# A change to a kernel

A Trainium2 kernel in raw Bass. Each change is traced through the code before it is run; then its result is given, and at the end why.

## The inputs

From the reference program:

~~~python
kernel_name = 'mk_adj_resnorm_d2_adj_512_d1fbb5'
_drawn_inputs = setup_inputs
def setup_inputs(seed: int = 0):
    np.random.seed(seed)
    _w = jnp.asarray
    def _rec_inputs():
        import jax
        import jax.numpy as jnp
        _gk = jax.random.key(seed)
        x = -0.0005207 + 1.001 * jax.random.normal(jax.random.fold_in(_gk, 1), (16, 1024, 512), jnp.float32)
        _a = jax.random.bernoulli(jax.random.fold_in(_gk, 2), 0.015625, (16, 1024, 1024))
        adj = _a.astype(jnp.int32)
        return x, adj
    x, adj = _rec_inputs()
    def _L0_gnn_setup():
        import jax, jax.numpy as jnp
        import numpy as np
        NEG_INF = -1e+30
        NEG_SLOPE = 0.2
        key = jax.random.key(seed)
        k1, k2, k3, k4, k5 = jax.random.split(key, 5)
        B, N, D, H = (2, 2048, 512, 8)
        k = D // H
        return {'x': jax.random.normal(k1, (B, N, D), dtype=jnp.float32), 'A': jax.random.randint(k2, (B, N, N), 0, 2, dtype=jnp.int32), 'W_proj': jax.random.normal(k3, (D, D), dtype=jnp.float32) * (1.0 / np.sqrt(D)), 'W_att': jax.random.normal(k4, (H, 2 * k), dtype=jnp.float32) * (1.0 / np.sqrt(2 * k)), 'b_att': jax.random.normal(k5, (H,), dtype=jnp.float32) * 0.01}
    _L0_gnn_all = _L0_gnn_setup()
    _L0_gnn_in = {k: v for k, v in _L0_gnn_all.items() if k in ('W_proj', 'W_att', 'b_att', )}
    del _L0_gnn_all
    def _L1_gnn_setup():
        import jax, jax.numpy as jnp
        import numpy as np
        NEG_INF = -9000000000000000.0
        ALPHA = 0.2
        key = jax.random.key(seed)
        k1, k2, k3, k4, k5 = jax.random.split(key, 5)
        B, N, F_in, F_out, H = (4, 2048, 512, 64, 8)
        x = jax.random.normal(k1, (B, N, F_in), dtype=jnp.float32)
        adj = jax.random.randint(k2, (B, N, N), 0, 2, dtype=jnp.int32)
        W = jax.random.normal(k3, (H, F_in, F_out), dtype=jnp.float32) * (1.0 / np.sqrt(F_in))
        a1 = jax.random.normal(k4, (H, F_out), dtype=jnp.float32) * (1.0 / np.sqrt(2 * F_out))
        a2 = jax.random.normal(k5, (H, F_out), dtype=jnp.float32) * (1.0 / np.sqrt(2 * F_out))
        return {'x': x, 'adj': adj, 'W': W, 'a1': a1, 'a2': a2}
    _L1_gnn_all = _L1_gnn_setup()
    _L1_gnn_in = {k: v for k, v in _L1_gnn_all.items() if k in ('W', 'a1', 'a2', )}
    del _L1_gnn_all
    return {
        "x": x,
        "adj": adj,
        "L0_gnn_W_proj": _L0_gnn_in["W_proj"],
        "L0_gnn_W_att": _L0_gnn_in["W_att"],
        "L0_gnn_b_att": _L0_gnn_in["b_att"],
        "L1_gnn_W": _L1_gnn_in["W"],
        "L1_gnn_a1": _L1_gnn_in["a1"],
        "L1_gnn_a2": _L1_gnn_in["a2"],
    }
def setup_inputs(seed=0):
    import zlib
    import numpy as np
    out = dict(_drawn_inputs(seed))
    spreads = {}
    factors = {'L0_gnn_b_att': 64.0}
    for name, (base, spread) in spreads.items():
        noise = np.random.default_rng([zlib.crc32(name.encode()), seed]).standard_normal(out[name].shape)
        drawn = base * np.exp(spread * noise) if base else spread * noise
        out[name] = jnp.asarray(drawn.astype(out[name].dtype))
    for name, factor in factors.items():
        out[name] = (out[name] * factor).astype(out[name].dtype)
    return out
~~~

## The kernel

This version passes the check below. Parts that the changes do not touch are left out, as marked.

~~~python
import numpy as np
import concourse.bass as bass
from concourse import mybir
from contextlib import ExitStack
fp32 = mybir.dt.float32
bf16 = mybir.dt.bfloat16
fp8 = mybir.dt.float8e4
int32 = mybir.dt.int32
ALU = mybir.AluOpType
ACT = mybir.ActivationFunctionType
AX = mybir.AxisListType
P = 128
B, N, D = 16, 1024, 512
H, K = 8, 64
T = N // P
F = D // P
KD = K + 1
PARTS = 3
W3 = PARTS * KD
UNITS = 2 * B
SLOPE = 0.2
EPS = 1e-5
EDGE = 2.0 ** -6
SIGN_TO_EDGE = 4
CHUNK = 2
NCHUNK = T // CHUNK
PAIR = 2
PAIRS = T // PAIR
ACCS = 4
assert H * K == D
def gat_two_layers(nc, x, adj, W0, att0, b0, W1, a1, a2, ident_in, select_in, out):
    ctx = ExitStack()
    with ctx:
        def sb(name, shape, dt):
            return ctx.enter_context(nc.sbuf_tensor(name, shape, dt))
        def pb(name, shape, dt):
            return ctx.enter_context(nc.psum_tensor(name, shape, dt))
        def sem(name):
            return ctx.enter_context(nc.semaphore(name))
        ident = sb("ident", [P, P], fp32)
        ident_b = sb("ident_b", [P, P], bf16)
        ones = sb("ones", [P, P], fp32)
        select = sb("select", [P, H, P], bf16)
        weight = [sb(f"weight{l}", [P, F, D], fp32) for l in range(2)]
        score_w = [sb(f"score_w{l}", [P, F, 2 * H], fp32) for l in range(2)]
        score_b = sb("score_b", [P, 2, 2 * H], fp32)
        half_neg = sb("half_neg", [P, PAIR], fp32)
        xs = [sb(f"xs{p}", [P, T, D], fp32) for p in range(2)]
        mask = [sb(f"mask{p}", [P, T, N], fp8) for p in range(2)]
        adj_rows = sb("adj_rows", [P, 2, N], bf16)
        xT = sb("xT", [P, 2, F, P], fp32)
        h_ones = [sb(f"h_ones{q}", [P, T, H, KD], fp32) for q in range(2)]
        sd = [sb(f"sd{q}", [P, T, 2 * H], fp32) for q in range(2)]
        sT = [sb(f"sT{q}", [P, N], bf16) for q in range(2)]
        s_parts = sb("s_parts", [P, T, P], bf16)
# ... lines 56 to 68 left out
        y_parts = [sb(f"y_parts{k}", [P, 2, T, PARTS, KD], bf16) for k in range(2)]
        sums = [sb(f"sums{k}", [P, T, 2, KD], fp32) for k in range(2)]
        den = [sb(f"den{k}", [P, 3, T], fp32) for k in range(2)]
        o = sb("o", [P, T, D], fp32)
        stats = sb("stats", [P, T, 6], fp32)
        mv = sb("mv", [P, T, 2], fp32)
        rstd = sb("rstd", [P, T], fp32)
        shift = sb("shift", [P, T], fp32)
        staged = sb("staged", [P, 2, 2, D], fp32)
        s_ps = pb("s_ps", [P, N], fp32)
        acc = [pb(f"acc{k}", [P, 512], fp32) for k in range(ACCS)]
        misc = pb("misc", [P, 512], fp32)
        misc_b = misc[:, :].bitcast(bf16).rearrange("p (t n) -> p t n", t=T)
        wide = pb("wide", [P, 512], fp32)
        const_in = sem("const_in")
        w_in = sem("w_in")
        att_in = sem("att_in")
        x_in = [[sem(f"x_in{p}{k}") for k in range(PAIRS)] for p in range(2)]
        adj_in = [sem(f"adj_in{k}") for k in range(2)]
        out_stored = [sem(f"out_stored{k}") for k in range(2)]
        setup_dve = sem("setup_dve")
# ... lines 90 to 92 left out
        attended = sem("attended")
        xT_ps = sem("xT_ps")
        h_ps = sem("h_ps")
        sd_ps = sem("sd_ps")
        mask_ps = sem("mask_ps")
        guard_ps = sem("guard_ps")
        sT_ps = sem("sT_ps")
        mean_ps = sem("mean_ps")
        signed = sem("signed")
        xT_copied = sem("xT_copied")
        h_copied = sem("h_copied")
        exps = sem("exps")
        mean_copied = sem("mean_copied")
        rounded = sem("rounded")
# ... lines 107 to 109 left out
        edges = sem("edges")
        rest = sem("rest")
        middle = sem("middle")
        sd_copied = sem("sd_copied")
        mask_copied = sem("mask_copied")
        guard = sem("guard")
        sT_made = sem("sT_made")
        sT_copied = sem("sT_copied")
        dens = sem("dens")
        residual = sem("residual")
# ... lines 120 to 122 left out
        combined = sem("combined")
        summed = sem("summed")
        rstds = sem("rstds")
        GUARD = 6
        def wait(eng, s, value):
            if not isinstance(value, int) or value > 0:
                eng.wait_ge(s, value)
        def stand_apart(eng):
            eng.sem_inc(passed, 1)
        def phases(eng, phase):
            phase(-1, 3)
            phase(0, 0)
            loops = B // 2 - 1
            with eng.Fori(0, loops) as i:
                for phi in (1, 2, 3):
                    phase(i, phi)
                phase(i + 1, 0)
            for phi in (1, 2, 3):
                phase(loops, phi)
            phase(loops + 1, 0)
        def parts_of(pair, phi):
            if not isinstance(pair, int):
                return True, True, True
            u = 4 * pair + phi
            return 0 <= u < UNITS, u + 1 < UNITS, u - 1 >= 0
        def next_phase(pair, phi):
            return (pair, phi + 1) if phi < 3 else (pair + 1, 0)
        def prev_phase(pair, phi):
            return (pair, phi - 1) if phi > 0 else (pair - 1, 3)
# ... lines 152 to 155 left out
        MASK_AT = [(0, 3), (2, 2), (3, 2), (3, 7), (4, 3), (4, 7), (5, 5), (6, 7)]
        TURN_AT = [(2, 5), (3, 0), (3, 3), (3, 6), (4, 1), (4, 4), (5, 0), (5, 3)]
        PROJECT_AT = [(2, 7), (3, 2), (3, 5), (3, 7), (4, 3), (4, 6), (5, 2), (5, 5)]
        def job(places, h, it):
            return places.index((h, it)) if (h, it) in places else None
        def heads_ahead(pair, phi, h):
            attn, prep, _ = parts_of(pair, phi)
            if h < H - 1:
                return (pair, phi, h + 1) if attn else None
            return (*next_phase(pair, phi), 0) if prep else None
        def head_behind(pair, phi, h):
            attn, _, ends = parts_of(pair, phi)
            if h > 0:
                return (pair, phi, h - 1) if attn else None
            return (*prev_phase(pair, phi), H - 1) if ends else None
        def unit(pair, phi):
            return 4 * pair + phi
        block = ctx.enter_context(nc.Block())
        @block.sync
        def _(sp):
            sp.dma_start(ident[:, :], ident_in).then_inc(const_in, 16)
            sp.dma_start(select[:, :, :].bitcast(mybir.dt.uint16), select_in).then_inc(const_in, 16)
            sp.dma_start(weight[0][:, :, :], W0.rearrange("(k p) o -> p k o", p=P)).then_inc(w_in, 16)
            for k in range(F):
                sp.dma_start(weight[1][:, k, :].rearrange("p (h o) -> p h o", h=H),
                             W1[:, k * P:(k + 1) * P, :].rearrange("h p o -> p h o")).then_inc(w_in, 16)
            for n, v in enumerate((att0[:, 0:K], att0[:, K:2 * K], a1, a2)):
                sp.dma_start(o[:, n, :].rearrange("p (h o) -> p h o", h=H),
                             v.rearrange("(a h) o -> a h o", a=1).to_broadcast([P, H, K])).then_inc(att_in, 16)
            sp.dma_start(score_b[:, 0, 0:H], b0.rearrange("(a h) -> a h", a=1).to_broadcast([P, H]))\
              .then_inc(att_in, 16)
            def load_x(g, p, k):
                tiles = slice(k * PAIR, (k + 1) * PAIR)
                src = x[bass.ds(g, 1)].rearrange("a (t p) d -> p (a t) d", p=P)
                sp.dma_start(xs[p][:, tiles, :], src[:, tiles, :]).then_inc(x_in[p][k], 16)
            for k in range(PAIRS):
                load_x(0, 0, k)
            def phase(pair, phi):
                attn, prep, ends = parts_of(pair, phi)
                done = T * unit(*prev_phase(pair, phi))
                g = graph_of(*prev_phase(pair, phi))
                final = ends and phi in (0, 3)
                for k in range(PAIRS):
                    if final:
                        wait(sp, applied, done + 2 * (k + 1))
                        dst = out[bass.ds(g, 1)].rearrange("a (t p) d -> p (a t) d", p=P)
                        sp.dma_start(dst[:, 2 * k:2 * k + 2, :], staged[:, k % 2, :, :])\
                          .then_inc(out_stored[k % 2], 16)
                    if prep and attn and phi in (0, 3):
                        load_x(mask_graph(pair, phi), (phi + 1) % 2, k)
# ... lines 206 to 209 left out
        def _(pool):
# ... lines 211 to 219 left out
            def scale_head(pair, phi, h):
                u, q = unit(pair, phi), phi % 2
                g = H * u + h
                if h == 0:
                    pool.wait_ge(exps, u + 1)
                    pool.wait_ge(h_copied, T * (u + 1))
                for k in range(2):
                    wait(pool, rest, 3 * g - 1 + k)
                    factor = uvpq[q][:, 2 + k, :, h:h + 1].to_broadcast([P, T, KD])
                    nc.gpsimd.tensor_tensor(y[:, k], h_ones[q][:, :, h, :], factor, ALU.mult).then_inc(scaled, 1)
            def rest_of_v(pair, phi, h):
                g = H * unit(pair, phi) + h
                pool.wait_ge(rounded, 2 * g + 1)
                nc.gpsimd.tensor_tensor(y[:, 0], y[:, 0], y_parts[h % 2][:, 0, :, 0, :], ALU.subtract)\
                  .then_inc(rest_v, 1)
            def combine_sums(pair, phi, h):
                u, q = unit(pair, phi), phi % 2
                g = H * u + h
                s = sums[h % 2]
                pool.wait_ge(acc_read, T * (g + 1))
                for k in range(2):
                    factor = uvpq[q][:, k, :, h:h + 1].to_broadcast([P, T, KD])
                    nc.gpsimd.tensor_tensor(s[:, :, k, :], s[:, :, k, :], factor, ALU.mult).then_inc(combined, 1)
                pool.wait_ge(combined, 6 * g + 2)
                nc.gpsimd.tensor_tensor(s[:, :, 0, :], s[:, :, 0, :], s[:, :, 1, :], ALU.add).then_inc(combined, 1)
            def divide_sums(pair, phi, h):
                u, q = unit(pair, phi), phi % 2
                g = H * u + h
                s, r = sums[h % 2], den[h % 2]
                o_h, fill = o[:, :, h * K:(h + 1) * K], s[:, :, 1, 0:K]
                pool.wait_ge(dens, 3 * g + 3)
                if h == 0:
                    wait(pool, residual, T * u)
                    pool.wait_ge(mean_copied, u + 1)
                nc.gpsimd.tensor_tensor(fill, r[:, 0:1, :].rearrange("p a t -> p t a").to_broadcast([P, T, K]),
                                        h_mean[q][:, h:h + 1, :].to_broadcast([P, T, K]), ALU.mult)\
# ... lines 256 to 261 left out
            def rstd_pair(pair, phi, k):
                n = PAIRS * unit(pair, phi) + k
                tiles = slice(k * PAIR, (k + 1) * PAIR)
                pool.wait_ge(normed, 2 * PAIR * (n + 1))
                stand_apart(pool)
                nc.gpsimd.tensor_scalar(rstd[:, tiles], mv[:, tiles, 1], EPS, None, ALU.add).then_inc(rstds, 1)
                nc.gpsimd.tensor_scalar(shift[:, tiles], mv[:, tiles, 0], -1.0, None, ALU.mult).then_inc(rstds, 1)
                pool.wait_ge(rstds, 4 * n + 1)
                nc.gpsimd.tensor_tensor(rstd[:, tiles], rstd[:, tiles], half_neg[:, :], ALU.pow).then_inc(rstds, 1)
                pool.wait_ge(rstds, 4 * n + 3)
                nc.gpsimd.tensor_tensor(shift[:, tiles], shift[:, tiles], rstd[:, tiles], ALU.mult).then_inc(rstds, 1)
# ... lines 273 to 284 left out
            def phase(pair, phi):
                attn, prep, ends = parts_of(pair, phi)
                if phi == 1 and not (isinstance(pair, int) and pair == B // 2 - 1):
                    pool.wait_ge(mask_ps, T * (2 * pair + 2))
                    for it in range(2):
                        load_adj(2 * pair + 2, it)
                for h in range(H):
                    ahead, behind = heads_ahead(pair, phi, h), head_behind(pair, phi, h)
                    norm = prev_phase(pair, phi) if ends and h in (2, 3) else None
                    if ahead:
                        scale_head(*ahead)
                    if norm and h == 2:
                        rstd_pair(*norm, 0)
                    if behind:
                        combine_sums(*behind)
                    if ahead:
                        rest_of_v(*ahead)
                    if norm and h == 3:
                        rstd_pair(*norm, 2)
                    if behind:
                        divide_sums(*behind)
                    if norm:
                        rstd_pair(*norm, 1 if h == 2 else 3)
                    for it in range(T):
                        if prep and job(PROJECT_AT, h, it) is not None:
                            sum_tile(*next_phase(pair, phi), job(PROJECT_AT, h, it))
                        t = job(MASK_AT, h, it)
                        if prep and phi in (0, 3) and t is not None and (t < T - 2 or phi == 3):
                            g = mask_graph(pair, phi)
                            pool.wait_ge(mask_ps, T * g + t + 1)
                            load_adj(g if t < T - 2 else g + 1, (t + 2) % T)
            phases(pool, phase)
        @block.scalar
        def _(act):
            def sign_tile(pair, phi, h, t):
                u, q = unit(pair, phi), phi % 2
                g = H * u + h
                if t == 0:
                    act.wait_ge(s_rows, g + 1)
                    act.wait_ge(sd_copied, T * (u + 1))
                    wait(act, attended, T * (g - 1))
                    stand_apart(act)
                nc.scalar.activation(neg[h % 2][:, t, :], s_ps[:, :], ACT.Sign,
# ... lines 328 to 332 left out
            def copy_xT(pair, phi, t):
                n = T * unit(pair, phi) + t
                act.wait_ge(xT_ps, n + 1)
                wait(act, sd_ps, n - 1)
                nc.scalar.activation(xT[:, t % 2], misc[:, :].rearrange("p (k n) -> p k n", k=F), ACT.Copy)\
                  .then_inc(xT_copied, 1)
            def copy_h(pair, phi, t):
                act.wait_ge(h_ps, T * unit(pair, phi) + t + 1)
                nc.scalar.activation(h_ones[phi % 2][:, t, :, 0:K], wide[:, :].rearrange("p (h o) -> p h o", h=H),
                                     ACT.Copy).then_inc(h_copied, 1)
            def apply_tile(pair, phi, t):
                u, p = unit(pair, phi), phi % 2
                k = t // PAIR
# ... lines 346 to 351 left out
                  .then_inc(applied, 1)
            SIGNS = {0: (0, 1), 1: (2,), 2: (3,), 3: (4,), 4: (5,), 5: (6,), 6: (7,)}
            HIGH = {1: 0, 2: 1}
            APPLY = {(2, 3): 0, (3, 0): 1, (3, 5): 2, (4, 0): 3}
            def phase(pair, phi):
                _, prep, ends = parts_of(pair, phi)
                nxt = next_phase(pair, phi)
                for h in range(H):
                    ahead = heads_ahead(pair, phi, h)
                    for it in range(T):
                        if h == 6 and it == 5 and prep:
                            act.wait_ge(guard, GUARD * (unit(*nxt) + 1))
                            nc.scalar.activation(uvpq[nxt[1] % 2][:, :, :, :], args[:, :, :, :], ACT.Exp)\
                              .then_inc(exps, 1)
                        if ahead:
                            for t in SIGNS.get(it, ()):
                                sign_tile(*ahead, t)
                            if it in HIGH:
                                high_part(*ahead, HIGH[it])
                        if ends and (h, it) in APPLY:
                            for k in range(PAIR):
                                apply_tile(*prev_phase(pair, phi), PAIR * APPLY[h, it] + k)
                        if prep and job(TURN_AT, h, it) is not None:
                            copy_xT(*nxt, job(TURN_AT, h, it))
                        if prep and job(PROJECT_AT, h, it) is not None:
                            copy_h(*nxt, job(PROJECT_AT, h, it))
                    if h == 7 and prep:
                        act.wait_ge(mean_ps, unit(*nxt) + 1)
                        nc.scalar.activation(h_mean[nxt[1] % 2][:, :, :],
                                             wide[:, :].rearrange("p (h o) -> p h o", h=H), ACT.Copy,
                                             scale=1.0 / N).then_inc(mean_copied, 1)
# ... lines 383 to 385 left out
        def _(dve):
            chain = [0]
            def link(ins):
                chain[0] += 1
                ins.then_inc(setup_dve, 1)
                dve.wait_ge(setup_dve, chain[0])
# ... lines 392 to 394 left out
            nc.vector.memset(d_max[:, :], 0.0)
            nc.vector.memset(s_parts[:, :, :], 0.0)
            link(nc.vector.memset(score_b[:, 1, :], 0.0))
            link(nc.vector.memset(score_b[:, 0, H:2 * H], 0.0))
            dve.wait_ge(const_in, 32)
            link(nc.vector.tensor_copy(ident_b[:, :], ident[:, :]))
            dve.wait_ge(w_in, 16 * (1 + F))
            dve.wait_ge(att_in, 16 * 5)
            for l in range(2):
                for n in range(2):
                    vec = o[:, 2 * l + n, :].rearrange("p (a c) -> p a c", a=1).to_broadcast([P, F, D])
                    tmp = o[:, 4:4 + F, :]
                    link(nc.vector.tensor_tensor(tmp, weight[l][:, :, :], vec, ALU.mult))
                    link(nc.vector.tensor_reduce(score_w[l][:, :, n * H:(n + 1) * H],
                                                 tmp.rearrange("p k (h o) -> p k h o", h=H), AX.X, ALU.add))
            def read_acc(pair, phi, h, it):
                g = H * unit(pair, phi) + h
                dve.wait_ge(attended, T * g + it + 1)
                if it == 0:
                    wait(dve, combined, 6 * (g - 1))
                nc.vector.tensor_reduce(sums[h % 2][:, it],
                                        acc[it % ACCS][:, 0:2 * W3].rearrange("p (k s c) -> p k c s", k=2, s=PARTS),
                                        AX.X, ALU.add).then_inc(acc_read, 1)
# ... lines 418 to 445 left out
            def denominators(pair, phi, h):
                g = H * unit(pair, phi) + h
                s, r = sums[h % 2], den[h % 2]
                dve.wait_ge(combined, 6 * g + 3)
                nc.vector.tensor_scalar(r[:, 0, :], s[:, :, 0, K], 0.0, None, ALU.is_equal).then_inc(dens, 1)
                dve.wait_ge(dens, 3 * g + 1)
                nc.vector.tensor_tensor(r[:, 1, :], s[:, :, 0, K], r[:, 0, :], ALU.add).then_inc(dens, 1)
                dve.wait_ge(dens, 3 * g + 2)
                nc.vector.reciprocal(r[:, 2, :], r[:, 1, :]).then_inc(dens, 1)
            def add_residual(pair, phi, t):
                u, p = unit(pair, phi), phi % 2
                if t == 0:
                    dve.wait_ge(combined, 6 * H * (u + 1))
                if phi < 2:
                    nc.vector.scalar_tensor_tensor(xs[p][:, t, :], o[:, t, :], 0.0, xs[p][:, t, :], ALU.max, ALU.add)\
                      .then_inc(residual, 1)
                else:
                    nc.vector.tensor_tensor(xs[p][:, t, :], o[:, t, :], xs[p][:, t, :], ALU.add).then_inc(residual, 1)
            def norm_tile(pair, phi, t):
                n = T * unit(pair, phi) + t
                dve.wait_ge(residual, n + 1)
                nc.vector.bn_stats(stats[:, t, :], xs[phi % 2][:, t, :]).then_inc(normed, 1)
                dve.wait_ge(normed, 2 * n + 1)
                stand_apart(dve)
                nc.vector.bn_aggr(mv[:, t, :], stats[:, t, :]).then_inc(normed, 1)
            def copy_sd(pair, phi, t):
                u = unit(pair, phi)
                dve.wait_ge(sd_ps, T * u + t + 1)
                nc.vector.tensor_tensor(sd[phi % 2][:, t, :], misc[:, 0:2 * H], score_b[:, phi // 2, :], ALU.add)\
                  .then_inc(sd_copied, 1)
            def copy_mask(g, p, it):
                dve.wait_ge(mask_ps, T * g + it + 1)
                stand_apart(dve)
                nc.vector.tensor_scalar(mask[p][:, :, it * P:(it + 1) * P], misc_b, 0.0, EDGE, ALU.is_gt, ALU.mult, saturate=False)\
                  .then_inc(mask_copied, 1)
            def guard_a(pair, phi):
                u, q = unit(pair, phi), phi % 2
                s, d = sd[q][:, :, 0:H], sd[q][:, :, H:2 * H]
                dve.wait_ge(sd_copied, T * (u + 1))
                nc.vector.tensor_reduce(d_max[:, 0:H], d.rearrange("p t h -> p h t"), AX.X, ALU.max)\
                  .then_inc(guard, 1)
                nc.vector.tensor_copy(s_parts[:, :, 0:H], s).then_inc(sT_made, 1)
                dve.wait_ge(sT_made, 4 * u + 1)
                nc.vector.tensor_tensor(s_rest[:, :, :], s, s_parts[:, :, 0:H], ALU.subtract).then_inc(sT_made, 1)
                dve.wait_ge(sT_made, 4 * u + 2)
# ... lines 491 to 516 left out
                nc.vector.tensor_copy(sT[phi % 2][:, :].rearrange("p (t n) -> p t n", t=T), misc_b)\
                  .then_inc(sT_copied, 1)
            EDGES = {1: 0, 3: 1, 5: 2, 7: 3}
            NORM = {(2, 0): 0, (2, 4): 1, (3, 1): 2, (3, 5): 3}
            def phase(pair, phi):
                attn, prep, ends = parts_of(pair, phi)
                nxt, prv = next_phase(pair, phi), prev_phase(pair, phi)
                for h in range(H):
                    ahead, behind = heads_ahead(pair, phi, h), head_behind(pair, phi, h)
                    for it in range(T):
                        if behind and it == 4:
                            denominators(*behind)
                        if ahead and it == 4:
                            rest_of_q(*ahead)
                            middle_part(*ahead, 1)
                        if ahead and it == 5:
                            middle_part(*ahead, 0)
                            low_part(*ahead, 0)
                        if ahead and it == 6:
                            low_part(*ahead, 1)
                        if ahead and it in EDGES:
                            make_edges(*ahead, EDGES[it])
                        if attn:
                            read_acc(pair, phi, h, it)
                        if ends and h == 1 and it < PAIRS:
                            for k in range(PAIR):
                                add_residual(*prv, PAIR * it + k)
                        if ends and (h, it) in NORM:
                            for k in range(PAIR):
                                norm_tile(*prv, PAIR * NORM[h, it] + k)
                        if prep and job(PROJECT_AT, h, it) is not None:
                            copy_sd(*nxt, job(PROJECT_AT, h, it))
                        if prep and phi in (0, 3) and job(MASK_AT, h, it) is not None:
                            copy_mask(mask_graph(pair, phi), (phi + 1) % 2, job(MASK_AT, h, it))
                        if prep and (h, it) == (5, 7):
                            guard_a(*nxt)
                        if prep and h == 6:
                            if it == 1:
                                guard_b(*nxt)
                            if it == 3:
                                guard_c(*nxt)
                            if it == 5:
                                copy_sT(*nxt)
            phases(dve, phase)
        @block.tensor
        def _(pe):
            def rows_of_s(pair, phi, h):
                u, q = unit(pair, phi), phi % 2
                g = H * u + h
                if h == 0:
                    pe.wait_ge(sT_copied, u + 1)
                wait(pe, signed, T * g)
                for k in range(2):
                    last = nc.tensor.matmul(s_ps[:, k * 512:(k + 1) * 512], select[:, h, :],
                                            sT[q][:, k * 512:(k + 1) * 512], start=True, stop=True)
# ... lines 572 to 604 left out
            def project(pair, phi, t):
                u, l = unit(pair, phi), phi // 2
                n = T * u + t
                pe.wait_ge(xT_copied, n + 1)
                if t == 0:
                    wait(pe, mean_copied, u)
                else:
                    pe.wait_ge(h_copied, n)
                for k in range(F):
                    last = nc.tensor.matmul(wide[:, :], xT[:, t % 2, k, :], weight[l][:, k, :],
                                            start=(k == 0), stop=(k == F - 1))
                last.then_inc(h_ps, 1)
                for k in range(F):
                    last = nc.tensor.matmul(misc[:, 0:2 * H], xT[:, t % 2, k, :], score_w[l][:, k, :],
                                            start=(k == 0), stop=(k == F - 1))
                last.then_inc(sd_ps, 1)
            def phase(pair, phi):
                attn, prep, ends = parts_of(pair, phi)
                nxt = next_phase(pair, phi)
                u = unit(*nxt)
                empty = (mask_copied, T * (2 * pair + 1 + phi)) if phi < 2 else (sT_copied, u)
                for h in range(H):
                    ahead = heads_ahead(pair, phi, h)
                    for it in range(T):
                        if ahead and (h, it) == (H - 1, 0):
                            rows_of_s(*ahead)
                        if it == T - 1 and h != H - 2:
                            after = (pair, phi, h + 2) if h < H - 2 else (*nxt, 1)
                            if (attn if h < H - 2 else prep):
                                rows_of_s(*after)
                        if attn:
                            attend(pair, phi, h, it)
                        if not prep:
                            continue
                        if job(TURN_AT, h, it) is not None:
                            wait(pe, *empty)
                            transpose_x(*nxt, job(TURN_AT, h, it))
                        if job(PROJECT_AT, h, it) is not None:
                            t = job(PROJECT_AT, h, it)
                            project(*nxt, t)
                            empty = (sd_copied, T * u + t + 1)
                        if h == 6 and it == 0:
                            wait(pe, *empty)
                            pe.wait_ge(guard, GUARD * u + 1)
                            nc.tensor.transpose(misc[:, 0:P], d_max[:, :], ident[:, :]).then_inc(guard_ps, 1)
                        if h == 6 and it == 2:
                            pe.wait_ge(guard, GUARD * u + 3)
                            nc.tensor.matmul(misc[:, 0:H], ones[:, :], d_diag[:, :], start=True, stop=True)\
                              .then_inc(guard_ps, 1)
                        if h == 6 and it == 4:
                            pe.wait_ge(guard, GUARD * u + 4)
                            pe.wait_ge(sT_made, 4 * (u + 1))
                            for t in range(T):
                                last = nc.tensor.transpose(misc_b[:, t, :], s_parts[:, t, :], ident_b[:, :])
                            last.then_inc(sT_ps, 1)
                            empty = (sT_copied, u + 1)
                        if phi in (0, 3) and job(MASK_AT, h, it) is not None:
                            g, t = mask_graph(pair, phi), job(MASK_AT, h, it)
                            wait(pe, *empty)
                            transpose_mask(g, t)
                            empty = (mask_copied, T * g + t + 1)
                        if h == 7 and it == 3:
                            pe.wait_ge(summed, (T - 1) * (u + 1))
                            pe.wait_ge(h_copied, T * (u + 1))
                            nc.tensor.matmul(wide[:, :], ones[:, :], h_sum[:, :], start=True, stop=True)\
                              .then_inc(mean_ps, 1)
            pe.wait_ge(setup_dve, 3 + 8)
            phases(pe, phase)
def kernel(x, adj, L0_gnn_W_proj, L0_gnn_W_att, L0_gnn_b_att, L1_gnn_W, L1_gnn_a1, L1_gnn_a2):
    import concourse.bacc as bacc
    from concourse.bass_utils import run_bass_kernel_spmd
    nc = bacc.Bacc("TRN2", target_bir_lowering=False, num_devices=1)
    select = np.zeros((P, H, P), np.uint16)
# ... lines 678 to 686 left out
    aps = [nc.dram_tensor(f"in_{n}", a.shape, mybir.dt.from_np(a.dtype), kind="ExternalInput").ap()
           for n, a in ins.items()]
    out = nc.dram_tensor("out_x", (B, N, D), fp32, kind="ExternalOutput").ap()
# ... lines 690 to 693 left out
~~~

## The check

Each version is built for the chip and then run in the instruction-level simulator with its race detector on. The run must end, and the outputs must be finite and agree with the reference within bounds. A version can fail by a data race, a semaphore race, a deadlock, NaN or inf, wrong values, a read of memory that it has not written, or a refusal by the build. The simulator fills memory that was never written with NaN and refuses most reads of bytes that still belong to an earlier tile.

## Change 1, to the kernel above

~~~diff
--- before.py
+++ after.py
@@ -26,6 +26,7 @@
 NCHUNK = T // CHUNK
 PAIR = 2
 PAIRS = T // PAIR
+HALF = D // 2
 ACCS = 4
 assert H * K == D
 def gat_two_layers(nc, x, adj, W0, att0, b0, W1, a1, a2, ident_in, select_in, out):
@@ -41,8 +42,9 @@
         ident_b = sb("ident_b", [P, P], bf16)
         ones = sb("ones", [P, P], fp32)
         select = sb("select", [P, H, P], bf16)
-        weight = [sb(f"weight{l}", [P, F, D], fp32) for l in range(2)]
-        score_w = [sb(f"score_w{l}", [P, F, 2 * H], fp32) for l in range(2)]
+        weight = [sb(f"weight{l}", [P, F, D + 2 * H], fp32) for l in range(2)]
+        score_w = [w[:, :, HALF:HALF + 2 * H] for w in weight]
+        att_vec = sb("att_vec", [P, 4, D], fp32)
         score_b = sb("score_b", [P, 2, 2 * H], fp32)
         half_neg = sb("half_neg", [P, PAIR], fp32)
         xs = [sb(f"xs{p}", [P, T, D], fp32) for p in range(2)]
@@ -69,7 +71,7 @@
         y_parts = [sb(f"y_parts{k}", [P, 2, T, PARTS, KD], bf16) for k in range(2)]
         sums = [sb(f"sums{k}", [P, T, 2, KD], fp32) for k in range(2)]
         den = [sb(f"den{k}", [P, 3, T], fp32) for k in range(2)]
-        o = sb("o", [P, T, D], fp32)
+        o = [sb(f"o{k}", [P, T, K], fp32) for k in range(2)]
         stats = sb("stats", [P, T, 6], fp32)
         mv = sb("mv", [P, T, 2], fp32)
         rstd = sb("rstd", [P, T], fp32)
@@ -80,9 +82,9 @@
         misc = pb("misc", [P, 512], fp32)
         misc_b = misc[:, :].bitcast(bf16).rearrange("p (t n) -> p t n", t=T)
         wide = pb("wide", [P, 512], fp32)
-        const_in = sem("const_in")
-        w_in = sem("w_in")
-        att_in = sem("att_in")
+        ident_loaded = sem("ident_loaded")
+        select_loaded = sem("select_loaded")
+        layer_in = [sem(f"layer_in{l}") for l in range(2)]
         x_in = [[sem(f"x_in{p}{k}") for k in range(PAIRS)] for p in range(2)]
         adj_in = [sem(f"adj_in{k}") for k in range(2)]
         out_stored = [sem(f"out_stored{k}") for k in range(2)]
@@ -93,13 +95,13 @@
         attended = sem("attended")
         xT_ps = sem("xT_ps")
         h_ps = sem("h_ps")
-        sd_ps = sem("sd_ps")
         mask_ps = sem("mask_ps")
         guard_ps = sem("guard_ps")
         sT_ps = sem("sT_ps")
         mean_ps = sem("mean_ps")
         signed = sem("signed")
         xT_copied = sem("xT_copied")
+        half_copied = sem("half_copied")
         h_copied = sem("h_copied")
         exps = sem("exps")
         mean_copied = sem("mean_copied")
@@ -168,28 +170,45 @@
             if h > 0:
                 return (pair, phi, h - 1) if attn else None
             return (*prev_phase(pair, phi), H - 1) if ends else None
+        def head_before(pair, phi, h):
+            attn, _, ends = parts_of(pair, phi)
+            if h > 1:
+                return (pair, phi, h - 2) if attn else None
+            return (*prev_phase(pair, phi), H - 2 + h) if ends else None
         def unit(pair, phi):
             return 4 * pair + phi
         block = ctx.enter_context(nc.Block())
         @block.sync
         def _(sp):
-            sp.dma_start(ident[:, :], ident_in).then_inc(const_in, 16)
-            sp.dma_start(select[:, :, :].bitcast(mybir.dt.uint16), select_in).then_inc(const_in, 16)
-            sp.dma_start(weight[0][:, :, :], W0.rearrange("(k p) o -> p k o", p=P)).then_inc(w_in, 16)
-            for k in range(F):
-                sp.dma_start(weight[1][:, k, :].rearrange("p (h o) -> p h o", h=H),
-                             W1[:, k * P:(k + 1) * P, :].rearrange("h p o -> p h o")).then_inc(w_in, 16)
-            for n, v in enumerate((att0[:, 0:K], att0[:, K:2 * K], a1, a2)):
-                sp.dma_start(o[:, n, :].rearrange("p (h o) -> p h o", h=H),
-                             v.rearrange("(a h) o -> a h o", a=1).to_broadcast([P, H, K])).then_inc(att_in, 16)
-            sp.dma_start(score_b[:, 0, 0:H], b0.rearrange("(a h) -> a h", a=1).to_broadcast([P, H]))\
-              .then_inc(att_in, 16)
             def load_x(g, p, k):
                 tiles = slice(k * PAIR, (k + 1) * PAIR)
                 src = x[bass.ds(g, 1)].rearrange("a (t p) d -> p (a t) d", p=P)
                 sp.dma_start(xs[p][:, tiles, :], src[:, tiles, :]).then_inc(x_in[p][k], 16)
-            for k in range(PAIRS):
+            def by_head(vector):
+                return vector.rearrange("(a h) o -> a h o", a=1).to_broadcast([P, H, K])
+            def load_vector(l, n, vector):
+                sp.dma_start(att_vec[:, 2 * l + n, :].rearrange("p (h o) -> p h o", h=H), by_head(vector))\
+                  .then_inc(layer_in[l], 16)
+            halves = (slice(0, HALF), slice(HALF + 2 * H, D + 2 * H))
+            sp.dma_start(ident[:, :], ident_in).then_inc(ident_loaded, 16)
+            load_x(0, 0, 0)
+            for n, cols in enumerate(halves):
+                sp.dma_start(weight[0][:, :, cols], W0.rearrange("(k p) o -> p k o", p=P)
+                             [:, :, n * HALF:(n + 1) * HALF]).then_inc(layer_in[0], 16)
+            load_vector(0, 0, att0[:, 0:K])
+            load_vector(0, 1, att0[:, K:2 * K])
+            sp.dma_start(score_b[:, 0, 0:H], b0.rearrange("(a h) -> a h", a=1).to_broadcast([P, H]))\
+              .then_inc(layer_in[0], 16)
+            for k in range(1, PAIRS):
                 load_x(0, 0, k)
+            sp.dma_start(select[:, :, :].bitcast(mybir.dt.uint16), select_in).then_inc(select_loaded, 16)
+            for k in range(F):
+                for n, cols in enumerate(halves):
+                    sp.dma_start(weight[1][:, k, cols].rearrange("p (h o) -> p h o", h=H // 2),
+                                 W1[n * (H // 2):(n + 1) * (H // 2), k * P:(k + 1) * P, :]
+                                 .rearrange("h p o -> p h o")).then_inc(layer_in[1], 16)
+            load_vector(1, 0, a1)
+            load_vector(1, 1, a2)
             def phase(pair, phi):
                 attn, prep, ends = parts_of(pair, phi)
                 done = T * unit(*prev_phase(pair, phi))
@@ -246,10 +265,10 @@
                 u, q = unit(pair, phi), phi % 2
                 g = H * u + h
                 s, r = sums[h % 2], den[h % 2]
-                o_h, fill = o[:, :, h * K:(h + 1) * K], s[:, :, 1, 0:K]
+                o_h, fill = o[h % 2][:, :, :], s[:, :, 1, 0:K]
                 pool.wait_ge(dens, 3 * g + 3)
+                wait(pool, residual, g - 1)
                 if h == 0:
-                    wait(pool, residual, T * u)
                     pool.wait_ge(mean_copied, u + 1)
                 nc.gpsimd.tensor_tensor(fill, r[:, 0:1, :].rearrange("p a t -> p t a").to_broadcast([P, T, K]),
                                         h_mean[q][:, h:h + 1, :].to_broadcast([P, T, K]), ALU.mult)\
@@ -293,18 +312,18 @@
                     norm = prev_phase(pair, phi) if ends and h in (2, 3) else None
                     if ahead:
                         scale_head(*ahead)
-                    if norm and h == 2:
-                        rstd_pair(*norm, 0)
+                    if norm:
+                        rstd_pair(*norm, 0 if h == 2 else 3)
                     if behind:
                         combine_sums(*behind)
                     if ahead:
                         rest_of_v(*ahead)
-                    if norm and h == 3:
-                        rstd_pair(*norm, 2)
+                    if norm and h == 2:
+                        rstd_pair(*norm, 1)
                     if behind:
                         divide_sums(*behind)
-                    if norm:
-                        rstd_pair(*norm, 1 if h == 2 else 3)
+                    if norm and h == 2:
+                        rstd_pair(*norm, 2)
                     for it in range(T):
                         if prep and job(PROJECT_AT, h, it) is not None:
                             sum_tile(*next_phase(pair, phi), job(PROJECT_AT, h, it))
@@ -333,13 +352,17 @@
             def copy_xT(pair, phi, t):
                 n = T * unit(pair, phi) + t
                 act.wait_ge(xT_ps, n + 1)
-                wait(act, sd_ps, n - 1)
+                wait(act, h_ps, 2 * (n - 1))
                 nc.scalar.activation(xT[:, t % 2], misc[:, :].rearrange("p (k n) -> p k n", k=F), ACT.Copy)\
                   .then_inc(xT_copied, 1)
             def copy_h(pair, phi, t):
-                act.wait_ge(h_ps, T * unit(pair, phi) + t + 1)
-                nc.scalar.activation(h_ones[phi % 2][:, t, :, 0:K], wide[:, :].rearrange("p (h o) -> p h o", h=H),
-                                     ACT.Copy).then_inc(h_copied, 1)
+                n = T * unit(pair, phi) + t
+                for k, bank, done in ((1, misc, half_copied), (0, wide, h_copied)):
+                    heads = slice(k * (H // 2), (k + 1) * (H // 2))
+                    act.wait_ge(h_ps, 2 * n + 2 - k)
+                    nc.scalar.activation(h_ones[phi % 2][:, t, heads, 0:K],
+                                         bank[:, 0:HALF].rearrange("p (h o) -> p h o", h=H // 2), ACT.Copy)\
+                      .then_inc(done, 1)
             def apply_tile(pair, phi, t):
                 u, p = unit(pair, phi), phi % 2
                 k = t // PAIR
@@ -352,7 +375,7 @@
                   .then_inc(applied, 1)
             SIGNS = {0: (0, 1), 1: (2,), 2: (3,), 3: (4,), 4: (5,), 5: (6,), 6: (7,)}
             HIGH = {1: 0, 2: 1}
-            APPLY = {(2, 3): 0, (3, 0): 1, (3, 5): 2, (4, 0): 3}
+            APPLY = {(2, 1): 0, (2, 4): 1, (2, 7): 2, (3, 2): 3}
             def phase(pair, phi):
                 _, prep, ends = parts_of(pair, phi)
                 nxt = next_phase(pair, phi)
@@ -396,17 +419,21 @@
             nc.vector.memset(s_parts[:, :, :], 0.0)
             link(nc.vector.memset(score_b[:, 1, :], 0.0))
             link(nc.vector.memset(score_b[:, 0, H:2 * H], 0.0))
-            dve.wait_ge(const_in, 32)
+            dve.wait_ge(ident_loaded, 16)
             link(nc.vector.tensor_copy(ident_b[:, :], ident[:, :]))
-            dve.wait_ge(w_in, 16 * (1 + F))
-            dve.wait_ge(att_in, 16 * 5)
-            for l in range(2):
-                for n in range(2):
-                    vec = o[:, 2 * l + n, :].rearrange("p (a c) -> p a c", a=1).to_broadcast([P, F, D])
-                    tmp = o[:, 4:4 + F, :]
-                    link(nc.vector.tensor_tensor(tmp, weight[l][:, :, :], vec, ALU.mult))
-                    link(nc.vector.tensor_reduce(score_w[l][:, :, n * H:(n + 1) * H],
-                                                 tmp.rearrange("p k (h o) -> p k h o", h=H), AX.X, ALU.add))
+            def score_weights(l, n, half):
+                cols = slice(half * HALF, (half + 1) * HALF)
+                w = weight[l][:, :, 0:HALF] if half == 0 else weight[l][:, :, HALF + 2 * H:D + 2 * H]
+                vec = att_vec[:, 2 * l + n, cols].rearrange("p (a c) -> p a c", a=1).to_broadcast([P, F, HALF])
+                tmp = staged[:, half].rearrange("p a d -> p (a d)").rearrange("p (k c) -> p k c", k=F)
+                link(nc.vector.tensor_tensor(tmp, w, vec, ALU.mult))
+                first = n * H + half * (H // 2)
+                link(nc.vector.tensor_reduce(score_w[l][:, :, first:first + H // 2],
+                                             tmp.rearrange("p k (h o) -> p k h o", h=H // 2), AX.X, ALU.add))
+            dve.wait_ge(layer_in[0], 16 * 5)
+            for n in range(2):
+                for half in range(2):
+                    score_weights(0, n, half)
             def read_acc(pair, phi, h, it):
                 g = H * unit(pair, phi) + h
                 dve.wait_ge(attended, T * g + it + 1)
@@ -452,26 +479,26 @@
                 nc.vector.tensor_tensor(r[:, 1, :], s[:, :, 0, K], r[:, 0, :], ALU.add).then_inc(dens, 1)
                 dve.wait_ge(dens, 3 * g + 2)
                 nc.vector.reciprocal(r[:, 2, :], r[:, 1, :]).then_inc(dens, 1)
-            def add_residual(pair, phi, t):
-                u, p = unit(pair, phi), phi % 2
-                if t == 0:
-                    dve.wait_ge(combined, 6 * H * (u + 1))
+            def add_residual(pair, phi, h):
+                p = phi % 2
+                x_h, o_h = xs[p][:, :, h * K:(h + 1) * K], o[h % 2][:, :, :]
+                dve.wait_ge(combined, 6 * (H * unit(pair, phi) + h + 1))
                 if phi < 2:
-                    nc.vector.scalar_tensor_tensor(xs[p][:, t, :], o[:, t, :], 0.0, xs[p][:, t, :], ALU.max, ALU.add)\
-                      .then_inc(residual, 1)
+                    nc.vector.scalar_tensor_tensor(x_h, o_h, 0.0, x_h, ALU.max, ALU.add).then_inc(residual, 1)
                 else:
-                    nc.vector.tensor_tensor(xs[p][:, t, :], o[:, t, :], xs[p][:, t, :], ALU.add).then_inc(residual, 1)
+                    nc.vector.tensor_tensor(x_h, o_h, x_h, ALU.add).then_inc(residual, 1)
             def norm_tile(pair, phi, t):
                 n = T * unit(pair, phi) + t
-                dve.wait_ge(residual, n + 1)
+                if t == 0:
+                    dve.wait_ge(residual, H * (unit(pair, phi) + 1))
                 nc.vector.bn_stats(stats[:, t, :], xs[phi % 2][:, t, :]).then_inc(normed, 1)
                 dve.wait_ge(normed, 2 * n + 1)
                 stand_apart(dve)
                 nc.vector.bn_aggr(mv[:, t, :], stats[:, t, :]).then_inc(normed, 1)
             def copy_sd(pair, phi, t):
                 u = unit(pair, phi)
-                dve.wait_ge(sd_ps, T * u + t + 1)
-                nc.vector.tensor_tensor(sd[phi % 2][:, t, :], misc[:, 0:2 * H], score_b[:, phi // 2, :], ALU.add)\
+                dve.wait_ge(h_ps, 2 * (T * u + t + 1))
+                nc.vector.tensor_tensor(sd[phi % 2][:, t, :], wide[:, HALF:HALF + 2 * H], score_b[:, phi // 2, :], ALU.add)\
                   .then_inc(sd_copied, 1)
             def copy_mask(g, p, it):
                 dve.wait_ge(mask_ps, T * g + it + 1)
@@ -517,13 +544,16 @@
                 nc.vector.tensor_copy(sT[phi % 2][:, :].rearrange("p (t n) -> p t n", t=T), misc_b)\
                   .then_inc(sT_copied, 1)
             EDGES = {1: 0, 3: 1, 5: 2, 7: 3}
-            NORM = {(2, 0): 0, (2, 4): 1, (3, 1): 2, (3, 5): 3}
+            NORM = {(1, 2): 0, (2, 0): 1, (2, 2): 2, (3, 0): 3}
             def phase(pair, phi):
                 attn, prep, ends = parts_of(pair, phi)
                 nxt, prv = next_phase(pair, phi), prev_phase(pair, phi)
                 for h in range(H):
                     ahead, behind = heads_ahead(pair, phi, h), head_behind(pair, phi, h)
+                    before = head_before(pair, phi, h)
                     for it in range(T):
+                        if before and it == 0:
+                            add_residual(*before)
                         if behind and it == 4:
                             denominators(*behind)
                         if ahead and it == 4:
@@ -538,9 +568,10 @@
                             make_edges(*ahead, EDGES[it])
                         if attn:
                             read_acc(pair, phi, h, it)
-                        if ends and h == 1 and it < PAIRS:
-                            for k in range(PAIR):
-                                add_residual(*prv, PAIR * it + k)
+                        if isinstance(pair, int) and (pair, phi) == (0, 0) and 1 <= h <= 4 and it == 2:
+                            if h == 1:
+                                dve.wait_ge(layer_in[1], 16 * (2 * F + 2))
+                            score_weights(1, (h - 1) // 2, (h - 1) % 2)
                         if ends and (h, it) in NORM:
                             for k in range(PAIR):
                                 norm_tile(*prv, PAIR * NORM[h, it] + k)
@@ -565,6 +596,8 @@
                 g = H * u + h
                 if h == 0:
                     pe.wait_ge(sT_copied, u + 1)
+                if isinstance(pair, int) and g == 0:
+                    pe.wait_ge(select_loaded, 16)
                 wait(pe, signed, T * g)
                 for k in range(2):
                     last = nc.tensor.matmul(s_ps[:, k * 512:(k + 1) * 512], select[:, h, :],
@@ -606,18 +639,18 @@
                 u, l = unit(pair, phi), phi // 2
                 n = T * u + t
                 pe.wait_ge(xT_copied, n + 1)
-                if t == 0:
-                    wait(pe, mean_copied, u)
-                else:
-                    pe.wait_ge(h_copied, n)
-                for k in range(F):
-                    last = nc.tensor.matmul(wide[:, :], xT[:, t % 2, k, :], weight[l][:, k, :],
-                                            start=(k == 0), stop=(k == F - 1))
-                last.then_inc(h_ps, 1)
-                for k in range(F):
-                    last = nc.tensor.matmul(misc[:, 0:2 * H], xT[:, t % 2, k, :], score_w[l][:, k, :],
-                                            start=(k == 0), stop=(k == F - 1))
-                last.then_inc(sd_ps, 1)
+                if isinstance(pair, int) and n == 0:
+                    pe.wait_ge(setup_dve, 3 + 8)
+                for bank, cols in ((misc, slice(HALF + 2 * H, D + 2 * H)), (wide, slice(0, HALF + 2 * H))):
+                    if bank is wide and t == 0:
+                        wait(pe, mean_copied, u)
+                    elif bank is wide:
+                        pe.wait_ge(h_copied, n)
+                        pe.wait_ge(sd_copied, n)
+                    for k in range(F):
+                        last = nc.tensor.matmul(bank[:, 0:cols.stop - cols.start], xT[:, t % 2, k, :],
+                                                weight[l][:, k, cols], start=(k == 0), stop=(k == F - 1))
+                    last.then_inc(h_ps, 1)
             def phase(pair, phi):
                 attn, prep, ends = parts_of(pair, phi)
                 nxt = next_phase(pair, phi)
@@ -642,7 +675,7 @@
                         if job(PROJECT_AT, h, it) is not None:
                             t = job(PROJECT_AT, h, it)
                             project(*nxt, t)
-                            empty = (sd_copied, T * u + t + 1)
+                            empty = (half_copied, T * u + t + 1)
                         if h == 6 and it == 0:
                             wait(pe, *empty)
                             pe.wait_ge(guard, GUARD * u + 1)
@@ -666,9 +699,12 @@
                         if h == 7 and it == 3:
                             pe.wait_ge(summed, (T - 1) * (u + 1))
                             pe.wait_ge(h_copied, T * (u + 1))
+                            pe.wait_ge(sd_copied, T * (u + 1))
                             nc.tensor.matmul(wide[:, :], ones[:, :], h_sum[:, :], start=True, stop=True)\
                               .then_inc(mean_ps, 1)
-            pe.wait_ge(setup_dve, 3 + 8)
+                if isinstance(pair, int) and (pair, phi) == (0, 0):
+                    pe.wait_ge(setup_dve, 3 + 16)
+            pe.wait_ge(setup_dve, 3)
             phases(pe, phase)
 def kernel(x, adj, L0_gnn_W_proj, L0_gnn_W_att, L0_gnn_b_att, L1_gnn_W, L1_gnn_a1, L1_gnn_a2):
     import concourse.bacc as bacc
~~~

### Trace

1. Hunks, in order.
- `HALF` = 256.
- `weight` becomes [P,4,528]; `score_w` is a view of columns 256:272; new `att_vec` [P,4,512].
- `o` becomes two [P,8,64] buffers.
- `const_in`, `w_in`, `att_in` give way to `ident_loaded`, `select_loaded`, `layer_in[0..1]`; `sd_ps` goes; `half_copied` comes.
- New `head_before`, two heads back.
- Sync loads are reordered and split into halves.
- `divide_sums` writes `o[h%2]` after `residual >= g-1`.
- Pool `rstd_pair` order: 0, 1, 2 at h=2, and 3 at h=3.
- `copy_xT` waits on `h_ps`; `copy_h` reads `misc`, then `wide`.
- `APPLY` moves earlier.
- `score_weights` uses `staged` as scratch; layer 1 is deferred to phase (0,0).
- `add_residual` is per head; `norm_tile` waits once; `copy_sd` reads `wide[:,256:272]`; `NORM` moves.
- PE waits on `select_loaded`; `project` writes `misc`, then `wide`; `empty` uses `half_copied`; the mean matmul waits on `sd_copied`; the `setup_dve` waits are split.

2. Space. Per partition, `weight` plus `score_w` was 16384+512 bytes and is now 2×8448 = 16896. `att_vec` adds 8192 and `o` drops from 16384 to 4096. The net is 4096 bytes less. The PSUM tensors are the same as before. The semaphore count rises by one.

3. Load counts. `layer_in[0]` gets 2 halves, 2 vectors and `b0`: 80, and the wait is `16 * 5`. `layer_in[1]` gets 8+2 = 10 DMAs: 160, and the wait is `16 * (2 * F + 2)`. Each wait is the full count, so no partial sum meets it. `setup_dve`: the old wait `3 + 8` with 8 links in the loop fixes 3 links before it. The new layer-0 loop adds 8 links, giving 11 before the first `project`. Layer 1 adds 8 in phase (0,0), giving 19 = `3 + 16`. The first layer-1 projection is for unit 2, in phase (0,1), after that wait. The counts agree.

4. `staged` as scratch: does `apply_tile` collide in phase (0,0)? There u=0 and `ends` is u-1 >= 0, which is false, so no apply runs. `tmp` is [P,4,256], written by the multiply and read by the reduce behind a `link`.

5. `h_ps` now rises by two per tile: `misc` gives 2n+1, `wide` gives 2n+2. `copy_h` with k=1 waits `2n+2-1` = 2n+1 and reads `misc`. With k=0 it waits 2n+2 and reads `wide[:,0:256]`. `copy_xT` waits 2(n-1), which is the end of project n-2, the last reader of the slot `t%2`. The write to `misc` in `project` follows `xT_copied >= n+1`. The next `misc` writer waits `half_copied`. One more possible occupant is a mask transpose between TURN t and PROJECT t. TURN 0 is at (2,5) and PROJECT 0 at (2,7), with no MASK in between. TURN 1 is at (3,0) and PROJECT 1 at (3,2), where project precedes the mask and `empty` covers it. The later pairs follow the same pattern, with no MASK between TURN and PROJECT. `misc` is ordered.

6. Readers of `wide`. Before the change, ScalarE alone read `wide` and VectorE alone read `misc[:,0:16]`. Now:
- ScalarE: `act.wait_ge(h_ps, 2 * n + 2 - k)` with k=0, then it reads `wide[:, 0:HALF]`.
- VectorE: `dve.wait_ge(h_ps, 2 * (T * u + t + 1))`, then it reads `wide[:, HALF:HALF + 2 * H]`.

For n=0 both wait for `h_ps >= 2`; for n=100 both wait for 202; for n=255 both wait for 512. `wide` is [P,512] fp32, 2048 bytes per partition, which is one bank, and both reads span all 128 partitions.

Is either read ordered after the other? `copy_sd` waits only on `h_ps`. `copy_h` waits only on `h_ps`. `h_copied` and `sd_copied` are awaited by PE and by later stages, never by the other reader before its read. In phase (-1,3), `attn` and `ends` are false. For h<7 VectorE has no `ahead` or `behind` work, only `copy_mask` and `copy_sd`. It therefore sits at `h_ps >= 2` while ScalarE copies `misc` and then turns to `wide` on the same increment.

The Trainium skill, PSUM — Partial Sum Buffer, states that any two of the three engines on one bank and quadrant at once raise a collision. It includes a ScalarE read against a VectorE read, and disjoint columns of the bank. It says to guard by bank and quadrant, not by address. The two reads are unordered accesses to one bank, from tile 0 of unit 0 onward, on every tile.

7. Writers of `wide`. For t>0 `project` waits on `h_copied >= n` and `sd_copied >= n`. For t=0 it waits `mean_copied >= u`, and the mean matmul now waits on both copies at T(u+1). The writes are closed; only the pair of readers in step 6 is open.

8. Residual. `divide_sums` of head g runs at h+1 on Pool. `add_residual` of head g runs at h+2, it=0, and waits `combined >= 6(g+1)`. Pool waits `residual >= g-1`, which means heads up to g-2, the previous user of `o[h%2]`, have been added. For g=2 the wait is 1, met by head 0 added at h=2. No cycle forms, because head g-2 is added before `denominators` of g. `norm_tile` t=0 at (1,2) waits 8(u+1), and heads 6 and 7 are added at (0,0) and (1,0) on the same queue.

9. Norm schedule, deadlock check. Pool at h=2 runs rstd 0, combine(1), `rest_of_v`, rstd 1, divide(1), rstd 2. These need NORM at (1,2), (2,0) and (2,2). VectorE first needs `combined` at (2,4), and combine(1) precedes rstd 1. ScalarE's `apply` 1 at (2,4) needs rstd 1, which follows `rest_of_v` needing `rounded` from HIGH at it=1, already issued. `apply` 2 at (2,7) needs rstd 2, after divide(1), which needs `dens` at VectorE (2,4). VectorE at (2,5) also needs `rest_v`, already given. `apply` 3 at (3,2) needs rstd 3 and NORM (3,0). Before that, `add_residual` of head 1 needs divide(1), which is done. The k order is 0, 1, 2, 3, so the `rstds` counts 4n+1 and 4n+3 hold. The printed lines show no cycle.

10. The waits inside `apply_tile`, `transpose_x` and the tail of `divide_sums` are left out and are not judged. This includes the order of the `xs` reloads against the earlier residual updates.

11. Weighing. The build constraints and the counts hold. The one fault shown by the printed lines is the unordered ScalarE and VectorE pair on the `wide` bank, met at the first projection. It would be missed only if the detector ignores read-against-read on disjoint columns of one bank. The forecast is a PSUM bank conflict, reported as a data race.

Verdict before the run: it fails with a data race (chance of passing: 22 in 100).

### Result

The version failed with a data race.

~~~text
PsumBankConflict: PSUM bank conflict (core 0): Activation READ(wide) and the earlier DVE READ(wide) both use PSUM bank 7, partitions 0-31, and nothing orders them: the earlier instruction is DVE instruction #19 and engine Activation is only synchronized with DVE instructions through #18.
Prior Instruction I-5035 : DVE TensorTensor wait:S[h_ps]>=2 out=[dt.float32@sd0_set:[[128, 128], [1, 16]]] in=[dt.float32@wide_set+256:[[512, 128], [1, 16]], dt.float32@score_b_set:[[32, 128], [1, 16]]] op=AluOpType.add  update:S[sd_copied]++1
Current Instruction I-2853 : ACT Activation wait:S[h_ps]>=2 out=[dt.float32@h_ones0_set:[[4160, 128], [65, 4], [1, 64]]] in=[dt.float32@wide_set:[[512, 128], [1, 256]], 0, 1, 0] func=ActivationFunctionType.Copy  update:S[h_copied]++1
~~~

## Trying a fix

Step 6 found this fault. The message pairs Activation I-2853, the `copy_h` read of `wide` (256 columns), with DVE I-5035, the `copy_sd` read at `wide_set+256`. Both wait only for `h_ps` >= 2 and use bank 7; Activation knows DVE only through #18. One reader must wait for the other's completion count.

~~~diff
--- before.py
+++ after.py
@@ -499,4 +499,5 @@
                 u = unit(pair, phi)
                 dve.wait_ge(h_ps, 2 * (T * u + t + 1))
+                dve.wait_ge(h_copied, T * u + t + 1)
                 nc.vector.tensor_tensor(sd[phi % 2][:, t, :], wide[:, HALF:HALF + 2 * H], score_b[:, phi // 2, :], ALU.add)\
                   .then_inc(sd_copied, 1)
~~~

`h_copied` rises once per tile, after the ScalarE read of `wide`, so count T*u+t+1 places `copy_sd` behind that read; the next `project` into `wide` (t>0), or after the last tile the mean matmul, already waits for `sd_copied`, which orders the next ScalarE read. The new risk is a cycle: ScalarE at (2,7) and (3,2) runs `apply_tile` before `copy_h`, but its norms come from earlier VectorE places. Left-out waits and a fault hidden behind the first remain the larger doubt. Chance of passing: 77 in 100.

The patched version passed the check.

The run confirms that no reported race on `wide` is left and that the added wait makes no deadlock; the patched version was not run on a chip. The patch cures the fault. It gives up the overlap of `copy_sd` with both copies of `copy_h`, and VectorE work queued behind waits too. The old `h_ps` wait is now redundant. Another place to mend is `copy_h`, with a wait on `sd_copied` before it reads `wide`.

## Why change 1 failed

The deciding rule comes from the Trainium skill, PSUM — Partial Sum Buffer: two engines must not use one bank and quadrant at once, even for reads of disjoint columns. By that page a chip raises a collision error and colliding readers mostly get wrong data; the chip case is not run.

Before the change only ScalarE read `wide`, and `copy_sd` read `misc`. The `copy_xT` read of `misc` came first, through `xT_copied`, `project` and `sd_ps`.

The trace in hindsight. Step 6 decided it, with the right pair, bank and wait value 2.

Two statements in step 6 are false. "VectorE alone read `misc[:,0:16]`": ScalarE's `copy_xT` read `misc[:, :]` too. "only `copy_mask` and `copy_sd`": `guard_a` at (5, 7) and `guard_b`, `guard_c`, `copy_sT` at h=6 also run. Neither affects tile 0. "On every tile" is not run; the message shows tile 0.

The result settles the doubt of step 11: the detector counts read against read on disjoint columns. Steps 8 and 9 rested on left-out lines (among them the tail of `divide_sums`, `high_part`, `apply_tile`); the patched version keeps that schedule and ends in the simulator. One statement in step 9 is false as written, "VectorE first needs `combined` at (2,4)": `add_residual` and `read_acc` already wait on `combined` at (2,0), for the count of head 0, whose `combine_sums` and `divide_sums` Pool runs at h=1. The trace named no second fault, and the patched version showed none.

To carry over. When a change packs a second matmul result into spare columns of a PSUM bank, list the engines that read or write that bank. Where two engines use the same quadrant of it, check that waits order their accesses, even for reads of disjoint columns; a shared increment that releases both orders neither.
